# Causal grouped-query attention followed by a slot-routed mixture of experts

A Trainium2 kernel in raw Bass, and a series of changes to it. Each change is traced through the code, then its result is given.

The kernel runs its phases one after another (prepare, projection, attention, dispatch, experts, combine), each as a block of per-engine programs ordered by explicit semaphores. In `attend`, SP loads queries, keys and values per group, and the tensor engine forms row-maximum products and scores in a PSUM `ring` of seven banks. DVE reduces the maxima, which are transposed and written by SP into extra rows of `qs`; ones rows in `ks` then make the scores come out with the maximum subtracted. The scalar engine applies the exponential, Pool masks the diagonal blocks, and the tensor engine accumulates the products with the values in `acc`. SP, the vector engine and the tensor engine walk the step list built by `program(s)`, the scalar engine and Pool follow the same steps, and `bank_of`, `before` and `turn` supply the thresholds for bank reuse.

## The inputs

The reference program's inputs, by name, type and shape:

~~~text
L0_attn_x: float32 [4, 2048, 256]
L0_attn_wq: float32 [256, 256]
L0_attn_wk: float32 [64, 256]
L0_attn_wv: float32 [64, 256]
L0_attn_wo: float32 [256, 256]
L0_ffn_norm_g: float32 [256]
L0_ffn_norm_b: float32 [256]
L0_ffn_slot_g: float32 [256]
L0_ffn_slot_b: float32 [256]
L0_ffn_scale: float32 [1]
L0_ffn_slot_embeds: float32 [16, 64, 256]
L0_ffn_Wg: float32 [16, 256, 512]
L0_ffn_bg: float32 [16, 512]
L0_ffn_Wu: float32 [16, 256, 512]
L0_ffn_bu: float32 [16, 512]
L0_ffn_Wd: float32 [16, 512, 256]
L0_ffn_bd: float32 [16, 256]
~~~

## The kernel

This version passes the check below. Parts that the changes do not touch are left out, as marked.

~~~python
from contextlib import ExitStack
import concourse.bass as bass
from concourse import mybir
ALU = mybir.AluOpType
ACT = mybir.ActivationFunctionType
AX = mybir.AxisListType
F32 = mybir.dt.float32
BF16 = mybir.dt.bfloat16
F32R = mybir.dt.float32r
RMAX = bass.bass_isa.ReduceOp.max
P = 128
B, S, D = 4, 2048, 256
NH, NKV, HD = 16, 4, 16
GS = NH // NKV
E, SL, F = 16, 64, 512
NS = E * SL
DK = D // P
EPS = 1e-5
LOW = -3.0e38
TOK = B * S
CH = 512
TPC = CH // P
CPB = S // CH
NCH = TOK // CH
TPB = S // P
SB = NS // P
Q_PART = (0, 0, 1)
K_PART = (0, 1, 0)
KR = HD * len(Q_PART)
RG = 64
NRG = P // RG
HL = GS // NRG
VW = 32
class Alloc:
    def __init__(self, nc, ctx, tag):
        self.nc, self.ctx, self.tag = nc, ctx, tag
    def sb(self, name, shape, dt=F32):
        return self.ctx.enter_context(self.nc.sbuf_tensor(f"{self.tag}_{name}", shape, dt))
    def ps(self, name, shape, dt=F32):
        return self.ctx.enter_context(self.nc.psum_tensor(f"{self.tag}_{name}", shape, dt))
    def sem(self, name):
        return self.ctx.enter_context(self.nc.semaphore(f"{self.tag}_{name}"))
def wait_apart(eng, sem, value, passed):
    eng.wait_ge(sem, value)
    eng.sem_inc(passed, 1)
def prepare(nc, w, io):
    with ExitStack() as ctx:
# ... lines 48 to 60 left out
        NLOAD = 13
# ... lines 62 to 77 left out
        with nc.Block() as block:
# ... lines 79 to 96 left out
            @block.gpsimd
            def _(pool):
                nc.gpsimd.memset(w["power"][:], -0.5).then_inc(zeroed, 1)
                nc.gpsimd.memset(ident[:], 0.0).then_inc(zeroed, 1)
                pool.wait_ge(zeroed, 2)
                nc.gpsimd.affine_select(out=ident[:], in_=ident[:], compare_op=ALU.not_equal, fill=1.0, base=0,
                                        pattern=[[-1, P]], channel_multiplier=1).then_inc(made, 1)
                nc.gpsimd.memset(w["causal"][:], 0.0).then_inc(zeroed, 1)
                nc.gpsimd.memset(w["ones"][:].bitcast(F32), 1.0).then_inc(zeroed, 1)
                pool.wait_ge(zeroed, 4)
                tri = w["causal"][:, CH - P:CH]
                nc.gpsimd.affine_select(out=tri, in_=tri, compare_op=ALU.is_ge, fill=LOW, base=0,
                                        pattern=[[-1, P]], channel_multiplier=1).then_inc(made, 1)
                pool.wait_ge(step, 2 * SB)
                nc.gpsimd.tensor_scalar(rs[:], mv[:, :, 1], EPS, None, ALU.add).then_inc(made, 1)
                pool.wait_ge(made, 3)
                nc.gpsimd.tensor_tensor(rs[:], rs[:], w["power"][:], ALU.pow).then_inc(rooted, 1)
            @block.vector
            def _(dve):
                n = 0
                def after(ins):
                    nonlocal n
                    ins.then_inc(step, 1)
                    n += 1
# ... lines 121 to 160 left out
            def _(pe):
                pe.wait_ge(made, 2)
                pe.wait_ge(loaded, 16 * (NLOAD + 1))
                for i, (parts, dest, _) in enumerate(jobs):
                    if i == 6:
                        pe.wait_ge(scaled, SB)
                    if i >= 8:
                        pe.wait_ge(kept, i - 7)
                    for src, rows, col in parts:
                        last = nc.tensor.transpose(bank[:, i % 8, col:col + rows], src, ident[0:rows, 0:rows])
                    last.then_inc(turned, 1)
def project(nc, w, io, scr):
    with ExitStack() as ctx:
# ... lines 174 to 198 left out
        NOUT = 6
        LAST = NCH - 1
# ... lines 201 to 204 left out
        def steps(step, eng):
            step(0, 0, 0)
            step(1, 0, 1)
            with eng.Fori(1, NCH // 2 - 2) as j:
                for q in range(2):
                    step(2 * j + q, j, q)
            for i in range(NCH - 4, NCH):
                step(i, i // 2, i % 2)
        known = lambda i: isinstance(i, int)
        with nc.Block() as block:
            @block.sync
            def _(sp):
# ... lines 217 to 220 left out
                def chunk(i, j, q):
                    sp.wait_ge(y_ready, i * TPC + TPC)
                    sp.dma_start(scr["y"][i], y[:, q]).then_inc(out[q], 16)
                    wait_apart(sp, low_ready, 3 * i + 6, passed)
                    for m in range(2):
                        sp.dma_start(scr["q_out"][i, m], part[:, q, m].bitcast(F32)).then_inc(out[q], 16)
                    sp.dma_start(scr["k_out"][i], part[64:128, q, 2].bitcast(F32)).then_inc(out[q], 16)
                    sp.wait_ge(yT_kept, DK * i + 2 * DK)
                    sp.dma_start(scr["yT_out"][i], yT[:, q]).then_inc(out[q], 16)
                    sp.wait_ge(v_ready, i + 2)
                    sp.dma_start(scr["v_out"][i], v[:, q].rearrange("p g t c -> p (g t c)")).then_inc(out[q], 16)
# ... lines 232 to 237 left out
            def _(dve):
# ... lines 239 to 241 left out
                def stats(r, i, j, q):
# ... lines 243 to 249 left out
                    for t in range(TPC):
                        nc.vector.bn_stats(st[:, r, t, :], src[:, q, t]).then_inc(st_done[r], 1)
                    wait_apart(dve, st_done[r], i * 2 * TPC + TPC, passed)
                    for t in range(TPC):
                        nc.vector.bn_aggr(mv[:, r, q, t, :], st[:, r, t, :]).then_inc(st_done[r], 1)
# ... lines 255 to 266 left out
                def splits(i, q):
                    for s in range(3):
                        dve.wait_ge(high_ready, 3 * i + s + 1)
                        r = rows(s)
                        nc.vector.tensor_tensor(part[r, q, s, 1, :], pj[r, s, :], part[r, q, s, 0, :].bitcast(F32),
                                                ALU.subtract).then_inc(low_ready, 1)
                def step(i, j, q):
                    if not known(i) or i + 2 <= LAST:
                        stats(0, i + 2, j + 1, q)
                    if not known(i) or i + 1 <= LAST:
                        norm(0, i + 1, j + q, 1 - q)
                        stats(1, i + 1, j + q, 1 - q)
                    splits(i, q)
                    if not known(i) or i + 1 <= LAST:
                        norm(1, i + 1, j + q, 1 - q)
# ... lines 282 to 287 left out
            @block.gpsimd
            def _(pool):
                def roots(r, i, q):
                    wait_apart(pool, st_done[r], i * 2 * TPC + 2 * TPC, passed)
                    nc.gpsimd.tensor_scalar(rs[:, r, q], mv[:, r, q, :, 1], EPS, None, ALU.add).then_inc(eps_added[r], 1)
                    pool.wait_ge(eps_added[r], i + 1)
                    nc.gpsimd.tensor_tensor(rs[:, r, q], rs[:, r, q], w["power"][:, 0:TPC],
                                            ALU.pow).then_inc(rs_ready[r], 1)
                def step(i, j, q):
                    if not known(i) or i + 2 <= LAST:
                        roots(0, i + 2, q)
                    if not known(i) or i + 1 <= LAST:
                        roots(1, i + 1, 1 - q)
                roots(0, 0, 0)
                roots(0, 1, 1)
                roots(1, 0, 0)
                steps(step, pool)
            @block.scalar
            def _(act):
                act.wait_ge(v_ones, 1)
                def x_turned(i, j, q):
                    if not known(i) or i >= 2:
                        act.wait_ge(pj_ready, 3 * (i - 1))
                    for k in range(DK):
                        act.wait_ge(xT_ready, DK * i + k + 1)
                        nc.scalar.copy(xT[:, q, k, :], xTp[:, k, :]).then_inc(xT_kept, 1)
                    if not known(i) or i + 2 <= LAST:
                        act.wait_ge(xn_ready, i * TPC + 3 * TPC)
                        act.dma_start(x[:, q], io["x"][i + 2]).then_inc(x_in[q], 16)
                def values(i, q):
                    act.wait_ge(vp_ready, i + 2)
                    nc.scalar.copy(v[:, q, :, :, 0:HD],
                                   vp[:, :, 0:64].rearrange("p t (g d) -> p g t d", g=NKV)).then_inc(v_ready, 1)
                def step(i, j, q):
                    if not known(i) or i >= 1:
# ... lines 323 to 342 left out
            def _(pe):
                def turn_x(i, q):
                    pe.wait_ge(xn_ready, i * TPC + 3 * TPC)
                    for k in range(DK):
                        pe.wait_ge(xT_kept, DK * i + k + 1)
                        for t in range(TPC):
                            last = nc.tensor.transpose(xTp[:, k, t * P:(t + 1) * P], xn[:, q, t, k * P:(k + 1) * P],
                                                       idn[:])
                        last.then_inc(xT_ready, 1)
                def turn_y(i, q):
                    pe.wait_ge(y_ready, i * TPC + TPC)
                    for k in range(DK):
                        pe.wait_ge(yT_kept, DK * i + k + 1)
                        for t in range(TPC):
                            last = nc.tensor.transpose(yTp[:, k, t * P:(t + 1) * P], y[:, q, t, k * P:(k + 1) * P],
                                                       idn[:])
                        last.then_inc(yT_ready, 1)
                def products(i, q):
                    pe.wait_ge(xT_kept, DK * i + 2 * DK)
                    for s in range(3):
                        pe.wait_ge(low_ready, 3 * i + s + 1)
                        for k in range(DK):
                            lhsT = w["wqT"][:, k, s * P:(s + 1) * P] if s < 2 else w["wkvT"][:, k, :]
                            last = nc.tensor.matmul(pj[:, s, :], lhsT, xT[:, q, k, :], start=(k == 0),
                                                    stop=(k == DK - 1))
                        last.then_inc(pj_ready, 1)
                def turn_v(i):
                    pe.wait_ge(v_ready, i + 1)
                    wait_apart(pe, vT_ready, i + 1, passed)
                    for t in range(TPC):
                        last = nc.tensor.transpose(vp[:, t, 0:64], vT[:, t * P:(t + 1) * P], idn[0:64, 0:64])
                    last.then_inc(vp_ready, 1)
                def step(i, j, q):
                    if not known(i) or i >= 1:
                        turn_v(i - 1)
                    products(i, q)
                    if not known(i) or i + 1 <= LAST:
                        turn_x(i + 1, 1 - q)
                    turn_y(i, q)
                turn_x(0, 0)
                steps(step, pe)
                turn_v(LAST)
def attend(nc, w, scr):
    def chunk_units(c):
        full = [(c, kb) for kb in range(TPC * c)]
        diag = [(c, TPC * c + i) for i in range(TPC)]
        if c == 0:
            return [diag[i] for i in (0, 3, 1, 2)]
        n = len(full) + TPC
        at = [(2 * i + 1) * n // (2 * TPC) for i in range(TPC)]
        rest = iter(full)
        return [diag[at.index(k)] if k in at else next(rest) for k in range(n)]
    UNITS = [u for c in range(CPB) for u in chunk_units(c)]
    NU = len(UNITS)
    NBG = B * NKV
    STEPS = NBG * NU
    MAXES = [(c, h, t, j) for c in range(CPB) for t in range(TPC) for j in range(c + 1) for h in (1, 0, 3, 2)]
    NM = len(MAXES)
    MPS = NM // NU
    NBANK = 7
    LEAD = 20
    AV_LAG = 2
    C_LAG = 4
    ROWS = GS * TPC
    NPR = 4
    first = [u for u in range(NU) if u == 0 or UNITS[u - 1][0] != UNITS[u][0]]
    final = [u for u in range(NU) if u == NU - 1 or UNITS[u + 1][0] != UNITS[u][0]]
    on_diag = [u for u, (c, kb) in enumerate(UNITS) if kb >= TPC * c]
    last_max = [max(n for n, x in enumerate(MAXES) if x[0] == c) + 1 for c in range(CPB)]
    ALL_STEPS = range(-LEAD, STEPS + C_LAG + 1)
    def unit(n):
        c, kb = UNITS[n % NU]
        return n // NU, c, kb, max(0, kb - TPC * c) * P
    def maxes_of(s):
        lo = MPS * (s + LEAD)
        return [k for k in range(lo, lo + MPS) if k < NBG * NM]
    def m_events(s):
        lo, hi = MPS * (s + LEAD), MPS * (s + LEAD + 1)
        return [(bg, c) for bg in range(NBG) for c in range(CPB) if lo < bg * NM + last_max[c] <= hi]
    def c_events(s, lag):
        n = s - lag
        return [(n // NU, UNITS[n % NU][0])] if 0 <= n < STEPS and n % NU in final else []
    def program(s):
        xs = [("x", k) for k in maxes_of(s)]
        ev = [("m",) + e for e in m_events(s - 1)] + [("c",) + e for e in c_events(s, C_LAG)]
        if not 0 <= s < STEPS:
            st = [None] * GS
        else:
            st = [("s", s, h) for h in range(GS)]
        av = [("a", s - AV_LAG)] if 0 <= s - AV_LAG < STEPS else []
        xs = xs + [None] * (MPS - len(xs))
        out = [st[0], xs[0], st[1], xs[1]] + ev + [xs[2], st[2], st[3], xs[3]] + av
        return [e for e in out if e]
    fills = [e for s in ALL_STEPS for e in program(s) if e[0] != "a"]
    bank_of = {e: n % NBANK for n, e in enumerate(fills)}
    before = {e: fills[n - NBANK] for n, e in enumerate(fills) if n >= NBANK}
    turn = {e: n for n, e in enumerate(e for e in fills if e[0] != "s")}
    with ExitStack() as ctx:
        a = Alloc(nc, ctx, "att")
        passed = a.sem("passed")
        qs = a.sb("qs", [P, NKV, CPB, HL * CH], F32R)
        ks = a.sb("ks", [P, NKV, S], F32R)
        v = a.sb("v", [P, NKV, TPB, VW])
        pr = a.sb("pr", [P, NPR, GS, CH])
        junk = a.sb("junk", [P, 2, CH], BF16)
        mx = a.sb("mx", [P, 2, ROWS, CPB])
        nm = a.sb("nm", [P, ROWS])
        nml = a.sb("nml", [P, NRG, 2, HL * TPC], F32R)
        mrow = a.sb("mrow", [2 * ROWS, CPB, P], F32R)
        cT = a.sb("cT", [P, 2, CH])
        rz = a.sb("rz", [P, TPC, GS])
        cn = a.sb("cn", [P, CPB, TPC, GS * HD])
        ring = a.ps("ring", [P, NBANK, CH])
        acc = a.ps("acc", [P, CH])
        sem = a.sem
        loaded = [sem(f"loaded{g}") for g in range(NKV)]
        zeroed = [sem(f"zeroed{g}") for g in range(NKV)]
        m_rows = [sem(f"m_rows{c}") for c in range(CPB)]
        c_out = [sem(f"c_out{c}") for c in range(CPB)]
        (ones_set, sT_ready, exp_done, mask_done, pv_done, mb_ready, mb_used, m_step, nm_ready,
         cT_ready, rz_ready) = (
            sem(n) for n in ("ones_set", "sT_ready", "exp_done", "mask_done", "pv_done", "mb_ready",
                             "mb_used", "m_step", "nm_ready", "cT_ready", "rz_ready"))
        NLD = NRG * (len(Q_PART) + len(K_PART)) + 1
        def wait_bank(pe, e):
            if e in before:
                kind = before[e][0]
                if kind == "s":
                    _, n, h = before[e]
                    pe.wait_ge(exp_done, GS * n + h + 1)
                else:
                    pe.wait_ge(mb_used, turn[before[e]] + 1)
        with nc.Block() as block:
            @block.sync
            def _(sp):
                def load(b, g):
                    for j in range(len(Q_PART)):
                        for rg in range(NRG):
                            r = slice(RG * rg + HD * j, RG * rg + HD * (j + 1))
                            if b == 0 and HD * j >= 32:
                                sp.wait_ge(zeroed[g], 2 * NRG)
                            sp.dma_start(qs[r, g].bitcast(F32), scr["q_in"][b, Q_PART[j], g, rg]).then_inc(loaded[g], 16)
                            sp.dma_start(ks[r, g].bitcast(F32), scr["k_in"][b, K_PART[j], g]).then_inc(loaded[g], 16)
                    sp.dma_start(v[:, g].rearrange("p (c t) w -> p c (t w)", c=CPB),
                                 scr["v_in"][b, :, g]).then_inc(loaded[g], 16)
                for g in range(NKV):
                    load(0, g)
                    for rg in range(NRG):
                        for hl in range(2):
                            row = RG * rg + KR + hl
                            sp.dma_start(ks[row:row + 1, g, :].bitcast(F32),
                                         w["ones"][0:S // 64, :].bitcast(F32)).then_inc(ones_set, 16)
                for s in ALL_STEPS:
                    for e in program(s):
                        if e[0] == "m":
                            _, bg, c = e
                            sp.wait_ge(mb_used, turn[e] + 1)
                            for rg in range(NRG):
                                row = RG * rg + KR
                                sp.dma_start(qs[row:row + 2, bg % NKV, c, :].bitcast(F32),
                                             mrow[rg * ROWS:(rg + 1) * ROWS, c, :].bitcast(F32)).then_inc(m_rows[c], 16)
                        elif e[0] == "c":
                            _, bg, c = e
                            g = bg % NKV
                            sp.wait_ge(mb_used, turn[e] + 1)
                            sp.dma_start(scr["ctx_out"][bg // NKV, c, :, :, g * GS * HD:(g + 1) * GS * HD],
                                         cn[:, c]).then_inc(c_out[c], 16)
                    bg = (s - AV_LAG) // NU
                    if s >= NU and (s - AV_LAG) % NU == 0 and bg + NKV - 1 < NBG:
                        sp.wait_ge(pv_done, bg * NU)
                        load((bg - 1) // NKV + 1, (bg - 1) % NKV)
                for c in range(CPB):
                    sp.wait_ge(c_out[c], 16 * NBG)
            @block.gpsimd
            def _(pool):
                for g in range(1, NKV):
                    for rg in range(NRG):
                        r = slice(RG * rg + 32, RG * (rg + 1))
                        nc.gpsimd.memset(qs[r, g].bitcast(F32), 0.0).then_inc(zeroed[g], 1)
                        nc.gpsimd.memset(ks[r, g].bitcast(F32), 0.0).then_inc(zeroed[g], 1)
                for n in range(STEPS):
                    if n % NU in on_diag:
                        bg, c, kb, off = unit(n)
                        wait_apart(pool, exp_done, GS * n + GS, passed)
                        blk = pr[:, n % NPR, :, off:off + P]
                        nc.gpsimd.affine_select(out=blk, in_=blk, compare_op=ALU.is_ge, fill=0.0, base=0,
                                                pattern=[[0, GS], [1, P]],
                                                channel_multiplier=-1).then_inc(mask_done, 1)
            @block.scalar
            def _(act):
                for s in ALL_STEPS:
                    if 0 <= s < STEPS:
                        bg, c, kb, off = unit(s)
                        if s >= NPR:
                            act.wait_ge(pv_done, s - NPR + 1)
                        for h in range(GS):
                            act.wait_ge(sT_ready, GS * s + h + 1)
                            nc.scalar.activation(pr[:, s % NPR, h, off:CH], ring[:, bank_of["s", s, h], off:CH],
                                                 ACT.Exp, scale=float(HD) ** -0.5).then_inc(exp_done, 1)
                    for bg, c in c_events(s, AV_LAG):
                        m = bg * CPB + c
                        act.wait_ge(pv_done, s - AV_LAG + 1)
                        if m >= 2:
                            act.wait_ge(rz_ready, m - 1)
                        nc.scalar.copy(cT[:, c % 2, :], acc[:, :]).then_inc(cT_ready, 1)
            @block.vector
            def _(dve):
                for rg in range(NRG):
                    r = slice(RG * rg + 32, RG * (rg + 1))
                    nc.vector.memset(qs[r, 0].bitcast(F32), 0.0).then_inc(zeroed[0], 1)
                    nc.vector.memset(ks[r, 0].bitcast(F32), 0.0).then_inc(zeroed[0], 1)
                for s in ALL_STEPS:
                    for e in program(s):
                        if e[0] in ("s", "a"):
                            continue
                        n, bank = turn[e], bank_of[e]
                        if e[0] == "x":
                            c, h, t, j = MAXES[e[1] % NM]
                            r = (h % NRG * HL + h // NRG) * TPC + t
                            dst = mx[:, c % 2, r, j:j + 1]
                            if j < c:
                                dve.wait_ge(mb_ready, n + 1)
                                nc.vector.tensor_reduce(dst, ring[:, bank, :], AX.X, ALU.max).then_inc(mb_used, 1)
                            else:
                                wd = (t + 1) * P
                                if n >= 2:
                                    dve.wait_ge(mb_used, n - 1)
                                wait_apart(dve, mb_ready, n + 1, passed)
                                nc.vector.tensor_tensor_reduce(junk[:, h % 2, 0:wd], ring[:, bank, 0:wd],
                                                               w["causal"][:, CH - wd:CH], 1.0, LOW, ALU.add, ALU.max,
                                                               dst).then_inc(mb_used, 1)
                        elif e[0] == "m":
                            _, bg, c = e
                            dve.wait_ge(mb_ready, n + 1)
                            if bg >= 1:
                                dve.wait_ge(m_rows[c], 16 * NRG * bg)
                            nc.vector.tensor_copy(mrow[:, c, :], ring[0:2 * ROWS, bank, 0:P]).then_inc(mb_used, 1)
                        else:
                            _, bg, c = e
                            ct = ring[:, bank, :].rearrange("p (t h w) -> p t h w", t=TPC, h=GS)
                            dve.wait_ge(mb_ready, n + 1)
                            dve.wait_ge(mb_used, n)
                            nc.vector.reciprocal(rz[:, :, :], ct[:, :, :, HD]).then_inc(rz_ready, 1)
                            dve.wait_ge(rz_ready, bg * CPB + c + 1)
                            if bg >= 1:
                                dve.wait_ge(c_out[c], 16 * bg)
                            nc.vector.tensor_tensor(cn[:, c].rearrange("p t (h d) -> p t h d", h=GS),
                                                    ct[:, :, :, 0:HD],
                                                    rz[:, :, :].unsqueeze(3).to_broadcast([P, TPC, GS, HD]),
                                                    ALU.mult).then_inc(mb_used, 1)
                    for bg, c in m_events(s):
                        m = bg * CPB + c
                        dve.wait_ge(mb_used, turn["x", maxes_of(s)[-1]] + 1)
                        nc.vector.tensor_reduce(nm[:], mx[:, c % 2, :, 0:c + 1], AX.X, ALU.max,
                                                negate=True).then_inc(m_step, 1)
                        dve.wait_ge(m_step, 2 * m + 1)
                        by_group = nm[:].rearrange("p (r x) -> p r x", r=NRG)
                        nc.vector.tensor_copy(nml[:, :, 0, :], by_group).then_inc(m_step, 1)
                        dve.wait_ge(m_step, 2 * m + 2)
                        nc.vector.tensor_tensor(nml[:, :, 1, :], by_group, nml[:, :, 0, :].bitcast(F32),
                                                ALU.subtract).then_inc(nm_ready, 1)
            @block.tensor
            def _(pe):
                for s in ALL_STEPS:
                    for e in program(s):
                        if e[0] == "s":
                            _, n, h = e
                            bg, c, kb, off = unit(n)
                            g, rg, hf = bg % NKV, h % NRG, h // NRG
                            if h == 0 and n % NU in first:
                                if n < NBG:
                                    pe.wait_ge(ones_set, 16 * 2 * NRG * NKV)
                                pe.wait_ge(m_rows[c], 16 * NRG * (bg + 1))
                            wait_bank(pe, e)
                            r = slice(RG * rg, RG * (rg + 1))
                            nc.tensor.matmul(ring[:, bank_of[e], off:CH], ks[r, g, kb * P:(kb + 1) * P],
                                             qs[r, g, c, hf * CH + off:(hf + 1) * CH],
                                             start=True, stop=True).then_inc(sT_ready, 1)
                        elif e[0] == "x":
                            k = e[1]
                            bg, (c, h, t, j) = k // NM, MAXES[k % NM]
                            g = bg % NKV
                            if k % NM == 0:
                                pe.wait_ge(loaded[g], 16 * NLD * (bg // NKV + 1))
                            wait_bank(pe, e)
                            r = slice(RG * (h % NRG), RG * (h % NRG) + KR)
                            q0 = h // NRG * CH + t * P
                            wd = CH if j < c else (t + 1) * P
                            nc.tensor.matmul(ring[:, bank_of[e], 0:wd], qs[r, g, c, q0:q0 + P],
                                             ks[r, g, j * CH:j * CH + wd], start=True, stop=True).then_inc(mb_ready, 1)
                        elif e[0] == "m":
                            _, bg, c = e
                            wait_bank(pe, e)
                            pe.wait_ge(nm_ready, bg * CPB + c + 1)
                            nc.tensor.transpose(ring[0:2 * ROWS, bank_of[e], 0:P],
                                                nml[:].rearrange("p r a x -> p (r a x)").bitcast(F32),
                                                w["ident"][:]).then_inc(mb_ready, 1)
                        elif e[0] == "c":
                            _, bg, c = e
                            wait_bank(pe, e)
                            pe.wait_ge(cT_ready, bg * CPB + c + 1)
                            for t in range(TPC):
                                last = nc.tensor.transpose(ring[:, bank_of[e], t * P:(t + 1) * P],
                                                           cT[:, c % 2, t * P:(t + 1) * P], w["ident"][:])
                            last.then_inc(mb_ready, 1)
                        else:
                            n = e[1]
                            bg, c, kb, off = unit(n)
                            pe.wait_ge(exp_done, GS * n + GS)
                            if n % NU in on_diag:
                                pe.wait_ge(mask_done, bg * len(on_diag) + on_diag.index(n % NU) + 1)
                            if n % NU in first and bg + c > 0:
                                pe.wait_ge(cT_ready, bg * CPB + c)
                            for h in range(GS):
                                last = nc.tensor.matmul(acc[VW * h:VW * (h + 1), off:CH], v[:, bg % NKV, kb, :],
                                                        pr[:, n % NPR, h, off:CH], start=(n % NU in first),
                                                        stop=(n % NU in final), skip_group_check=True)
                            last.then_inc(pv_done, 1)
def dispatch(nc, w, scr):
    HB = SB // 2
    with ExitStack() as ctx:
        a = Alloc(nc, ctx, "dis")
        passed = a.sem("passed")
        yT = a.sb("yT", [P, 2, DK, CH])
        yTh, yTl = a.sb("yTh", [P, CPB, DK, CH], F32R), a.sb("yTl", [P, CPB, DK, CH], F32R)
        y = a.sb("y", [P, TPB, D + 2])
        lg = a.sb("lg", [P, TPB, NS])
# ... lines 670 to 679 left out
        sem = a.sem
        yT_in = [sem(f"yT_in{c}") for c in range(CPB)]
        y_in = [sem(f"y_in{c}") for c in range(CPB)]
        e_out0, e_out1, z_out, s_out = (sem(n) for n in ("e_out0", "e_out1", "z_out", "s_out"))
        e_out = [e_out0, e_out1]
        (ones_set, lp_ready, lg_ready, nr_ready, cm_done, ca_ready, e1_ready, d_ready, rz_ready, sl_ready, slT_ready, slT_kept) = (
            sem(n) for n in ("ones_set", "lp_ready", "lg_ready", "nr_ready", "cm_done", "ca_ready", "e1_ready",
                             "d_ready", "rz_ready", "sl_ready", "slT_ready",
                             "slT_kept"))
# ... lines 689 to 691 left out
        credits = [(slT_kept, DK * SB), (ca_ready, 2), (e_out0, 16), (e_out1, 16),
                   (z_out, 16), (s_out, 16 * 2 * SB), (lg_ready, 2), (sub_p, TPB), (sub_v, TPB), (d_free, 1)]
        bank = lambda s: (lp if s < HB else dp)[:, s % HB, :]
        with nc.Block() as block:
            @block.sync
            def _(sp):
                for s, n in credits:
                    sp.sem_inc(s, n)
                def slots_out(b):
                    for s in range(SB):
                        sp.wait_ge(slT_kept, DK * (b * SB + SB + s + 1))
                        for k in range(DK):
                            sp.dma_start(scr["slot_out"][b, s, k],
                                         slT[:, s % HB, k, :].rearrange("p (e j) -> p e j", e=2)).then_inc(s_out, 16)
                def load_y(b, c, first):
                    if not first:
                        sp.wait_ge(d_free, 2 * TPB * (b - 1) + TPB + TPC * c + TPC + 1)
                    sp.dma_start(y[:, TPC * c:TPC * (c + 1), 0:D], scr["y_in"][b, c]).then_inc(y_in[c], 16)
                def batch(b, first):
                    for c in range(CPB):
                        if not (first and c < 2):
                            sp.wait_ge(yT_split, b * CPB + c - 1)
                        sp.dma_start(yT[:, c % 2], scr["yT_in"][b, c]).then_inc(yT_in[c], 16)
                    for c in range(CPB):
                        load_y(b, c, first)
                    if not first:
# ... lines 718 to 731 left out
            def _(act):
                with act.Fori(0, B) as b:
# ... lines 734 to 747 left out
                    for n in range(2 * TPB):
                        hf, t = divmod(n, TPB)
                        act.wait_ge(sub_v if t % 2 else sub_p, (b + 1) * TPB + hf * (TPB // 2) + t // 2 + 1)
                        cols = lg[:, t, hf * 512:(hf + 1) * 512]
                        nc.scalar.activation(cols, cols, ACT.Exp).then_inc(d_ready, 1)
# ... lines 753 to 763 left out
            def _(dve):
                nc.vector.memset(y[:, :, D:D + 2], 1.0).then_inc(ones_set, 1)
                def less_max(b, hf, t):
                    h = slice(hf * 512, (hf + 1) * 512)
                    dve.wait_ge(ca_ready, 2 * b + hf + 3)
                    dve.wait_ge(e1_ready, b * TPB + t + 1)
                    nc.vector.tensor_tensor(lg[:, t, h], lg[:, t, h], ca[:, h], ALU.subtract).then_inc(sub_v, 1)
# ... lines 771 to 799 left out
            @block.gpsimd
            def _(pool):
                with pool.Fori(0, B) as b:
                    pool.wait_ge(lg_ready, b * TPB + 2)
                    for c in range(CPB):
                        wait_apart(pool, yT_in[c], 16 * b + 16, passed)
                        nc.gpsimd.tensor_copy(yTh[:, c], yT[:, c % 2]).then_inc(yT_high, 1)
                        pool.wait_ge(yT_high, b * CPB + c + 1)
                        nc.gpsimd.tensor_tensor(yTl[:, c], yT[:, c % 2], yTh[:, c].bitcast(F32),
                                                ALU.subtract).then_inc(yT_split, 1)
                    pool.wait_ge(sub_v, (b + 1) * TPB)
                    for hf in range(2):
                        h = slice(hf * 512, (hf + 1) * 512)
                        pool.wait_ge(sub_p, (b + 1) * TPB + hf * (TPB // 2))
                        wait_apart(pool, cm_done, b * TPB + TPB, passed)
                        nc.gpsimd.partition_all_reduce(ca[:, h], cm[:, h], P, RMAX).then_inc(ca_ready, 1)
                        pool.wait_ge(ca_ready, 2 * b + hf + 3)
                        for t in range(0, TPB, 2):
                            pool.wait_ge(e1_ready, b * TPB + t + 1)
                            nc.gpsimd.tensor_tensor(lg[:, t, h], lg[:, t, h], ca[:, h],
                                                    ALU.subtract).then_inc(sub_p, 1)
            @block.tensor
            def _(pe):
                pe.wait_ge(ones_set, 1)
                with pe.Fori(0, B) as b:
                    pe.wait_ge(slT_kept, DK * (b * SB + HB))
                    for t in range(TPB):
                        if t % TPC == 0:
                            pe.wait_ge(yT_split, b * CPB + t // TPC + 1)
                        pe.wait_ge(lg_ready, b * TPB + t + 1)
                        for h in range(2):
# ... lines 831 to 842 left out
                    def turn(hf):
                        for s in range(hf * HB, (hf + 1) * HB):
                            pe.wait_ge(sl_ready, b * SB + s + 1)
                            for k in range(DK):
                                last = nc.tensor.transpose(bank(s)[:, k * P:(k + 1) * P], sl[:, s % HB, k * P:(k + 1) * P],
                                                           w["ident"][:])
                            last.then_inc(slT_ready, 1)
# ... lines 850 to 860 left out
def experts(nc, w, io, scr):
    FB = F // P
    RB = B * SL // P
    NB = 4
    NGU, NDN = 3, 2
# ... lines 866 to 886 left out
                def load_gu(e):
                    q = e % NB
                    if e >= NB:
                        sp.wait_ge(gu_ready, 2 * (e - NB) + 2)
                    for dst, src in ((sl[:, q], scr["slot_in"][e]), (wg[:, q], io["Wg"][e]), (wu[:, q], io["Wu"][e])):
                        sp.dma_start(dst, src).then_inc(gu_in[q], 16)
                def load_down(e):
                    q = e % NB
                    if e >= NB:
                        sp.wait_ge(o_ready, e - NB + 1)
                        sp.wait_ge(eo_ready, RB * (e - NB + 1))
                    for dst, src in ((wd[:, q], io["Wd"][e]), (bd[:, q], io["bd"][e].partition_broadcast(P))):
                        sp.dma_start(dst, src).then_inc(down_in[q], 16)
                def store(e):
                    sp.wait_ge(eo_ready, RB * (e + 1))
                    for b in range(B):
                        r = slice(SL * (b % 2), SL * (b % 2) + SL)
                        sp.dma_start(scr["eo_out"][e, b], eo[r, e % 2, b // 2, :]).then_inc(out[e % 2], 16)
# ... lines 905 to 916 left out
            def _(act):
                for e in range(E):
                    for f in range(FB):
                        act.wait_ge(gu_ready, 2 * e + f // 2 + 1)
                        if e >= 2:
                            act.wait_ge(h_ready, FB * (e - 2) + f + 1)
                        nc.scalar.activation(gate[:, e % 2, f, :], gp[:, f, :], ACT.Gelu,
                                             bias=w["bgT"][:, f, e:e + 1]).then_inc(gate_ready, 1)
            @block.vector
            def _(dve):
                def hidden(e):
                    if e >= 2:
                        dve.wait_ge(o_ready, e - 1)
                    for f in range(FB):
                        dve.wait_ge(gate_ready, FB * e + f + 1)
                        nc.vector.scalar_tensor_tensor(out=h[:, e % 2, f, :], in0=up[:, f, :],
                                                       scalar=w["buT"][:, f, e:e + 1], in1=gate[:, e % 2, f, :],
                                                       op0=ALU.add, op1=ALU.mult).then_inc(h_ready, 1)
                def output(e):
                    dve.wait_ge(o_ready, e + 1)
                    dve.wait_ge(down_in[e % NB], 16 * NDN * (e // NB + 1))
                    if e >= 2:
                        dve.wait_ge(out[e % 2], 16 * B * (e // 2))
                    for r in range(RB):
                        nc.vector.tensor_tensor(eo[:, e % 2, r, :], op[:, e % 2, r, :], bd[:, e % NB, :],
                                                ALU.add).then_inc(eo_ready, 1)
# ... lines 943 to 961 left out
                def down(e):
                    pe.wait_ge(down_in[e % NB], 16 * NDN * (e // NB + 1))
                    pe.wait_ge(h_ready, FB * e + FB)
                    if e >= 2:
                        pe.wait_ge(eo_ready, RB * (e - 1))
                    for r in range(RB):
                        for f in range(FB):
                            last = nc.tensor.matmul(op[:, e % 2, r, :], h[:, e % 2, f, r * P:(r + 1) * P],
                                                    wd[:, e % NB, f, :], start=(f == 0), stop=(f == FB - 1))
                    last.then_inc(o_ready, 1)
# ... lines 972 to 976 left out
def combine(nc, w, io, scr):
    NB = 4
    with ExitStack() as ctx:
# ... lines 980 to 1005 left out
        with nc.Block() as block:
# ... lines 1007 to 1024 left out
                def store(b, t):
                    act.wait_ge(o_ready, b * TPB + t + 1 + NB)
                    act.dma_start(io["out_tile"][b, t], o[:, t % 2]).then_inc(out[t % 2], 16)
# ... lines 1028 to 1081 left out
            @block.gpsimd
            def _(pool):
                nc.gpsimd.tensor_copy(woh[:], w["woT"][:]).then_inc(wo_high, 1)
                pool.wait_ge(wo_high, 1)
                nc.gpsimd.tensor_tensor(wol[:], w["woT"][:], woh[:].bitcast(F32), ALU.subtract).then_inc(wo_split, 1)
                for b in range(B):
                    pool.wait_ge(eo_in[b], 16)
                    nc.gpsimd.tensor_copy(eoh[:, b], eo[:, b]).then_inc(eo_high, 1)
                    pool.wait_ge(eo_high, b + 1)
                    nc.gpsimd.tensor_tensor(eol[:, b], eo[:, b], eoh[:, b].bitcast(F32),
                                            ALU.subtract).then_inc(eo_split, 1)
# ... lines 1093 to 1129 left out
def block_kernel(nc, x, wq, wk, wv, wo, norm_g, norm_b, slot_g, slot_b, scale, slot_embeds,
                 Wg, bg, Wu, bu, Wd, bd, out):
    def dram(name, shape, dt=F32):
        return nc.dram_tensor(name, shape, dt, kind="Internal").ap()
# ... lines 1134 to 1184 left out
_INS = ['L0_attn_x', 'L0_attn_wq', 'L0_attn_wk', 'L0_attn_wv', 'L0_attn_wo', 'L0_ffn_norm_g', 'L0_ffn_norm_b',
        'L0_ffn_slot_g', 'L0_ffn_slot_b', 'L0_ffn_scale', 'L0_ffn_slot_embeds', 'L0_ffn_Wg', 'L0_ffn_bg',
        'L0_ffn_Wu', 'L0_ffn_bu', 'L0_ffn_Wd', 'L0_ffn_bd']
_OUTS = [((B, S, D), 'float32')]
def kernel(**inputs):
# ... lines 1190 to 1195 left out
    for name in _INS:
        a = _np.ascontiguousarray(inputs[name])
        arrays[f"in_{name}_dram"] = a
        args.append(nc.dram_tensor(f"in_{name}_dram", a.shape, _mybir.dt.from_np(a.dtype), kind="ExternalInput").ap())
    for i, (shape, dtype) in enumerate(_OUTS):
        dt = _mybir.dt.from_np(_np.dtype(dtype))
        args.append(nc.dram_tensor(f"out_{i}_dram", shape, dt, kind="ExternalOutput").ap())
# ... lines 1203 to 1207 left out
~~~

## The check

Each version is built for the chip and then run in the instruction-level simulator with its race detector on. The run must end, and the outputs must be finite and agree with the reference within bounds. A version can fail by a data race (a PSUM bank conflict among them), a semaphore race, a deadlock, NaN or inf, wrong values, a read of memory that it has not written, or a refusal by the build. The simulator fills memory that was never written with NaN and refuses most reads of bytes that still belong to an earlier tile.

## Change 1, to the kernel above

~~~diff
--- before.py
+++ after.py
@@ -396,7 +396,17 @@
     NU = len(UNITS)
     NBG = B * NKV
     STEPS = NBG * NU
-    MAXES = [(c, h, t, j) for c in range(CPB) for t in range(TPC) for j in range(c + 1) for h in (1, 0, 3, 2)]
+    def chunk_maxes(c, rg):
+        heads = [h for h in range(GS) if h % NRG == rg]
+        full = [(c, h, t, j) for t in range(TPC) for h in heads for j in range(c)]
+        diag = [(c, h, t, c) for t in (3, 0, 2, 1) for h in heads]
+        if rg == 0:
+            diag = diag[len(diag) // 2:] + diag[:len(diag) // 2]
+        n = len(full) + len(diag)
+        at = {(2 * i + 1) * n // (2 * len(diag)) for i in range(len(diag))}
+        full, diag = iter(full), iter(diag)
+        return [next(diag) if k in at else next(full) for k in range(n)]
+    MAXES = [x for c in range(CPB) for pair in zip(chunk_maxes(c, 1), chunk_maxes(c, 0)) for x in pair]
     NM = len(MAXES)
     MPS = NM // NU
     NBANK = 7
@@ -485,14 +495,17 @@
                             sp.dma_start(ks[r, g].bitcast(F32), scr["k_in"][b, K_PART[j], g]).then_inc(loaded[g], 16)
                     sp.dma_start(v[:, g].rearrange("p (c t) w -> p c (t w)", c=CPB),
                                  scr["v_in"][b, :, g]).then_inc(loaded[g], 16)
-                for g in range(NKV):
+                def load_first(g):
                     load(0, g)
                     for rg in range(NRG):
                         for hl in range(2):
                             row = RG * rg + KR + hl
                             sp.dma_start(ks[row:row + 1, g, :].bitcast(F32),
                                          w["ones"][0:S // 64, :].bitcast(F32)).then_inc(ones_set, 16)
+                load_first(0)
                 for s in ALL_STEPS:
+                    if s >= 0 and s % NU == (0 if s < NU else NU // 2) and s // NU + 1 < NKV:
+                        load_first(s // NU + 1)
                     for e in program(s):
                         if e[0] == "m":
                             _, bg, c = e
@@ -520,6 +533,8 @@
                         r = slice(RG * rg + 32, RG * (rg + 1))
                         nc.gpsimd.memset(qs[r, g].bitcast(F32), 0.0).then_inc(zeroed[g], 1)
                         nc.gpsimd.memset(ks[r, g].bitcast(F32), 0.0).then_inc(zeroed[g], 1)
+                for g in range(1, NKV):
+                    pool.wait_ge(zeroed[g], 2 * NRG)
                 for n in range(STEPS):
                     if n % NU in on_diag:
                         bg, c, kb, off = unit(n)
@@ -611,7 +626,7 @@
                             g, rg, hf = bg % NKV, h % NRG, h // NRG
                             if h == 0 and n % NU in first:
                                 if n < NBG:
-                                    pe.wait_ge(ones_set, 16 * 2 * NRG * NKV)
+                                    pe.wait_ge(ones_set, 16 * 2 * NRG * (g + 1))
                                 pe.wait_ge(m_rows[c], 16 * NRG * (bg + 1))
                             wait_bank(pe, e)
                             r = slice(RG * rg, RG * (rg + 1))
~~~

The change reorders `MAXES`, moves the first loads of groups 1 to 3 from before the step loop into it, adds Pool waits on `zeroed`, and lowers the `ones_set` threshold to a per-group count. Two things are to be checked: whether the tensor engine waits for each group's ones rows in `ks` before its first scores, and whether SP reaches each `load_first` without waiting on work that needs it.

`first` is 0, 4, 12 and 24 and `NBG` is 16, so `if n < NBG:` holds only at steps 0, 4 and 12, all with `g` 0. The threshold there is 64, the four ones transfers of group 0. `load_first(1)` runs at `s` 0 and raises the same `ones_set` from 64 to 128. Before it SP waits only for the maxima of chunks 0 and 1 and for `zeroed[0]` and `zeroed[1]`; no line holds it until the tensor engine has passed its step 0 wait. The Trainium skill (DMA: Bandwidth & Descriptors) says that a later transfer's early engine completions can fill a shared count. So 64 does not identify group 0's transfers: a semaphore race, harmful on a chip too.

A second fault lies at steps 40, 80 and 120, where groups 1 to 3 wait for no ones at all; step 0 comes first.

The calls at `s` 0, 60 and 100 stand no later than their groups' maxima, which start at 20, 60 and 100. SP's earlier waits concern earlier programs, so no circle forms.

Verdict: it fails with a semaphore race.

Result: the version failed with a semaphore race.

~~~text
SemaphoreRace: PE (I-17124) waits for semaphore $151 att_ones_set >= 64, which can be met by SP (I-1550) (incremented it to 16), SP (I-1551) (incremented it to 32), SP (I-1552) (incremented it to 48), SP (I-1553) (incremented it to 64) and also by SP (I-1575) (incremented it to 80), SP (I-1576) (incremented it to 96), SP (I-1577) (incremented it to 112), SP (I-1578) (incremented it to 128): on hardware the wait may pass after either.
~~~

## Change 2, to the kernel above

~~~diff
--- before.py
+++ after.py
@@ -400,7 +400,8 @@
     NM = len(MAXES)
     MPS = NM // NU
     NBANK = 7
-    LEAD = 20
+    LEAD = 22
+    M_LAG = 2
     AV_LAG = 2
     C_LAG = 4
     ROWS = GS * TPC
~~~

The change raises `LEAD` from 20 to 22, so row maxima run two steps further ahead of the scores, and defines a constant `M_LAG`. Two things are to be checked: whether `mrow` and the `qs` max rows keep each chunk's values until their readers finish under the `m_rows` counts, and whether `bank_of`, `before` and `turn` still order every reuse of a `ring` bank.

DVE writes `mrow[:, c, :]` behind `dve.wait_ge(m_rows[c], 16 * NRG * bg)`. Each event adds 32 to its chunk's own semaphore, so 32·`bg` means that the previous group's two transfers have left `mrow`. The events now fall at steps 40·`bg` -18, -10, +2 and +18; the scores start at +0, +4, +12 and +24, behind `pe.wait_ge(m_rows[c], 16 * NRG * (bg + 1))`. A `qs` row pair is rewritten for `bg` + 4 only after `mb_used` counts a transpose issued behind all scores of `bg`. Matmuls complete in program order, as the Trainium skill (TensorE: Matmul & The Clock Gate) states, so those readers have finished.

`fills` is rebuilt over `range(-22, 645)`. Ahead of the first score stand 88 maxima and 2 transposes, so that score is fill 90, in bank 6. It replaces fill 83, a maximum of turn 83, and waits for `mb_used` 84. Fill 97, a maximum, replaces that score and waits for `exp_done` 1. DVE and the scalar engine consume in the same order, so each threshold names the bank's last reader. `M_LAG` is read by no line of `attend`.

Verdict: it passes the check.

Result: the version passed the check.

## Change 3, to the kernel above

~~~diff
--- before.py
+++ after.py
@@ -396,7 +396,17 @@
     NU = len(UNITS)
     NBG = B * NKV
     STEPS = NBG * NU
-    MAXES = [(c, h, t, j) for c in range(CPB) for t in range(TPC) for j in range(c + 1) for h in (1, 0, 3, 2)]
+    def chunk_maxes(c, rg):
+        heads = [h for h in range(GS) if h % NRG == rg]
+        full = [(c, h, t, j) for t in range(TPC) for h in heads for j in range(c)]
+        diag = [(c, h, t, c) for t in (3, 0, 2, 1) for h in heads]
+        if rg == 0:
+            diag = diag[len(diag) // 2:] + diag[:len(diag) // 2]
+        n = len(full) + len(diag)
+        at = {(2 * i + 1) * n // (2 * len(diag)) for i in range(len(diag))}
+        full, diag = iter(full), iter(diag)
+        return [next(diag) if k in at else next(full) for k in range(n)]
+    MAXES = [x for c in range(CPB) for pair in zip(chunk_maxes(c, 1), chunk_maxes(c, 0)) for x in pair]
     NM = len(MAXES)
     MPS = NM // NU
     NBANK = 7
@@ -405,6 +415,7 @@
     C_LAG = 4
     ROWS = GS * TPC
     NPR = 4
+    FIRST_LOADS = {0: 1, 20: 2, 60: 3}
     first = [u for u in range(NU) if u == 0 or UNITS[u - 1][0] != UNITS[u][0]]
     final = [u for u in range(NU) if u == NU - 1 or UNITS[u + 1][0] != UNITS[u][0]]
     on_diag = [u for u, (c, kb) in enumerate(UNITS) if kb >= TPC * c]
@@ -459,9 +470,10 @@
         zeroed = [sem(f"zeroed{g}") for g in range(NKV)]
         m_rows = [sem(f"m_rows{c}") for c in range(CPB)]
         c_out = [sem(f"c_out{c}") for c in range(CPB)]
-        (ones_set, sT_ready, exp_done, mask_done, pv_done, mb_ready, mb_used, m_step, nm_ready,
+        ones_set = [sem(f"ones_set{g}") for g in range(NKV)]
+        (sT_ready, exp_done, mask_done, pv_done, mb_ready, mb_used, m_step, nm_ready,
          cT_ready, rz_ready) = (
-            sem(n) for n in ("ones_set", "sT_ready", "exp_done", "mask_done", "pv_done", "mb_ready",
+            sem(n) for n in ("sT_ready", "exp_done", "mask_done", "pv_done", "mb_ready",
                              "mb_used", "m_step", "nm_ready", "cT_ready", "rz_ready"))
         NLD = NRG * (len(Q_PART) + len(K_PART)) + 1
         def wait_bank(pe, e):
@@ -485,7 +497,7 @@
                             sp.dma_start(ks[r, g].bitcast(F32), scr["k_in"][b, K_PART[j], g]).then_inc(loaded[g], 16)
                     sp.dma_start(v[:, g].rearrange("p (c t) w -> p c (t w)", c=CPB),
                                  scr["v_in"][b, :, g]).then_inc(loaded[g], 16)
-                for g in range(NKV):
+                def load_first(g):
                     load(0, g)
                     for rg in range(NRG):
                         for hl in range(2):
@@ -611,7 +623,7 @@
                             g, rg, hf = bg % NKV, h % NRG, h // NRG
                             if h == 0 and n % NU in first:
                                 if n < NBG:
-                                    pe.wait_ge(ones_set, 16 * 2 * NRG * NKV)
+                                    pe.wait_ge(ones_set[g], 16 * 2 * NRG)
                                 pe.wait_ge(m_rows[c], 16 * NRG * (bg + 1))
                             wait_bank(pe, e)
                             r = slice(RG * rg, RG * (rg + 1))
~~~

The change reorders `MAXES`, turns the loop of first loads into a function `load_first`, defines `FIRST_LOADS`, and makes `ones_set` a list indexed by group in the tensor engine's wait. Two things are to be checked: whether batch 0 of every group is loaded so that the waits on `loaded[g]` can end, and whether the wait under `n < NBG` covers every group's ones rows in `ks`.

Batch 0 was loaded by the loop over `g`, which is now the body of `def load_first(g):`. No line of `attend` calls that function or reads `FIRST_LOADS`. Each group therefore misses its 13 transfers, and `loaded[0]` stays at 0. Before product `k` 0 the tensor engine waits for `loaded[0]` to reach 208, so it issues nothing. DVE waits for `mb_ready` 1 and leaves `mb_used` at 0. SP goes straight into its step loop; at step -16, 18 maxima precede the event of chunk 0, so SP waits for `mb_used` 19. Its only other `load` call first runs at step 42 behind `pv_done` 40. SP waits on DVE, DVE on the tensor engine, and the tensor engine on a load that SP cannot reach: a deadlock.

The test `n < NBG` is true at steps 0, 4 and 12, all in group 0, so only `ones_set[0]` is awaited. Steps 40, 80 and 120, the first scores of groups 1 to 3, have no wait for their ones rows. That second fault is never reached, because the tensor engine stops at its first wait.

Verdict: it deadlocks.

Result: the version deadlocked.

~~~text
DeadlockException: Deadlock detected!
simulate(): machine quiescent with 52 timeline(s) still parked — deadlock:
  core 0 I-1536: parked on SemWait { wait: SyncWait { sync_type: semaphore, id: 160, ant_name: Some("att_mb_used"), wait_mode: sem_ge_imm, wait_value: Some(19), wait_reg: None }, receive_overhead_ns: 0 }
  core 0 I-16884: parked on DeviceAcquire { device: Engine { engine: PE, component: WAIT_STAGE }, role: OTHER, parts: DeviceParts { mask: 65535, mode: 0 } }
  core 0 I-16884: parked on SemWait { wait: SyncWait { sync_type: semaphore, id: 135, ant_name: Some("att_loaded0"), wait_mode: sem_ge_imm, wait_value: Some(208), wait_reg: None }, receive_overhead_ns: 29 }
  core 0 I-16885: parked on DeviceAcquire { device: Engine { engine: PE, component: WAIT_STAGE }, role: OTHER, parts: DeviceParts { mask: 65535, mode: 0 } }
[cut]
~~~

## Change 4, to the kernel above

~~~diff
--- before.py
+++ after.py
@@ -396,7 +396,17 @@
     NU = len(UNITS)
     NBG = B * NKV
     STEPS = NBG * NU
-    MAXES = [(c, h, t, j) for c in range(CPB) for t in range(TPC) for j in range(c + 1) for h in (1, 0, 3, 2)]
+    def chunk_maxes(c, rg):
+        heads = [h for h in range(GS) if h % NRG == rg]
+        full = [(c, h, t, j) for t in range(TPC) for h in heads for j in range(c)]
+        diag = [(c, h, t, c) for t in (3, 0, 2, 1) for h in heads]
+        if rg == 0:
+            diag = diag[len(diag) // 2:] + diag[:len(diag) // 2]
+        n = len(full) + len(diag)
+        at = {(2 * i + 1) * n // (2 * len(diag)) for i in range(len(diag))}
+        full, diag = iter(full), iter(diag)
+        return [next(diag) if k in at else next(full) for k in range(n)]
+    MAXES = [x for c in range(CPB) for pair in zip(chunk_maxes(c, 1), chunk_maxes(c, 0)) for x in pair]
     NM = len(MAXES)
     MPS = NM // NU
     NBANK = 7
@@ -405,6 +415,7 @@
     C_LAG = 4
     ROWS = GS * TPC
     NPR = 4
+    FIRST_LOADS = {0: 1, 20: 2, 60: 3}
     first = [u for u in range(NU) if u == 0 or UNITS[u - 1][0] != UNITS[u][0]]
     final = [u for u in range(NU) if u == NU - 1 or UNITS[u + 1][0] != UNITS[u][0]]
     on_diag = [u for u, (c, kb) in enumerate(UNITS) if kb >= TPC * c]
@@ -459,9 +470,10 @@
         zeroed = [sem(f"zeroed{g}") for g in range(NKV)]
         m_rows = [sem(f"m_rows{c}") for c in range(CPB)]
         c_out = [sem(f"c_out{c}") for c in range(CPB)]
-        (ones_set, sT_ready, exp_done, mask_done, pv_done, mb_ready, mb_used, m_step, nm_ready,
+        ones_set = [sem(f"ones_set{g}") for g in range(NKV)]
+        (sT_ready, exp_done, mask_done, pv_done, mb_ready, mb_used, m_step, nm_ready,
          cT_ready, rz_ready) = (
-            sem(n) for n in ("ones_set", "sT_ready", "exp_done", "mask_done", "pv_done", "mb_ready",
+            sem(n) for n in ("sT_ready", "exp_done", "mask_done", "pv_done", "mb_ready",
                              "mb_used", "m_step", "nm_ready", "cT_ready", "rz_ready"))
         NLD = NRG * (len(Q_PART) + len(K_PART)) + 1
         def wait_bank(pe, e):
@@ -485,14 +497,17 @@
                             sp.dma_start(ks[r, g].bitcast(F32), scr["k_in"][b, K_PART[j], g]).then_inc(loaded[g], 16)
                     sp.dma_start(v[:, g].rearrange("p (c t) w -> p c (t w)", c=CPB),
                                  scr["v_in"][b, :, g]).then_inc(loaded[g], 16)
-                for g in range(NKV):
+                def load_first(g):
                     load(0, g)
                     for rg in range(NRG):
                         for hl in range(2):
                             row = RG * rg + KR + hl
                             sp.dma_start(ks[row:row + 1, g, :].bitcast(F32),
-                                         w["ones"][0:S // 64, :].bitcast(F32)).then_inc(ones_set, 16)
+                                         w["ones"][0:S // 64, :].bitcast(F32)).then_inc(ones_set[g], 16)
+                load_first(0)
                 for s in ALL_STEPS:
+                    if s in FIRST_LOADS:
+                        load_first(FIRST_LOADS[s])
                     for e in program(s):
                         if e[0] == "m":
                             _, bg, c = e
@@ -520,6 +535,8 @@
                         r = slice(RG * rg + 32, RG * (rg + 1))
                         nc.gpsimd.memset(qs[r, g].bitcast(F32), 0.0).then_inc(zeroed[g], 1)
                         nc.gpsimd.memset(ks[r, g].bitcast(F32), 0.0).then_inc(zeroed[g], 1)
+                for g in range(1, NKV):
+                    pool.wait_ge(zeroed[g], 2 * NRG)
                 for n in range(STEPS):
                     if n % NU in on_diag:
                         bg, c, kb, off = unit(n)
@@ -610,8 +627,8 @@
                             bg, c, kb, off = unit(n)
                             g, rg, hf = bg % NKV, h % NRG, h // NRG
                             if h == 0 and n % NU in first:
-                                if n < NBG:
-                                    pe.wait_ge(ones_set, 16 * 2 * NRG * NKV)
+                                if bg < NKV and c == 0:
+                                    pe.wait_ge(ones_set[g], 16 * 2 * NRG)
                                 pe.wait_ge(m_rows[c], 16 * NRG * (bg + 1))
                             wait_bank(pe, e)
                             r = slice(RG * rg, RG * (rg + 1))
~~~

The change reorders `MAXES`, issues the first loads of groups 1 to 3 inside SP's step loop by `FIRST_LOADS`, gives each group its own `ones_set`, and adds Pool waits on `zeroed`. Two things are to be checked: whether SP reaches each `load_first` without waiting on work that needs that load, and whether each group's first scores wait for its ones rows through `ones_set[g]`.

`load_first(0)` stands before the loop, and `FIRST_LOADS` places groups 1, 2 and 3 at `s` 0, 20 and 60. Maxima of group `g` start at step 40·`g` - 20, that is 20, 60 and 100, where the tensor engine waits for `loaded[g]` 208. Every `mb_used` wait that SP passes earlier belongs to an event in a program before the load's step; up to `s` 60 these events are of groups 0 and 1 only. The `pv_done` 40 at step 42 needs groups 0 and 1 alone. Inside `load`, `zeroed[g]` reaches 4 from four Pool memsets that wait for nothing. SP therefore reaches each load without needing it.

Each `load_first` issues four ones transfers, 64 increments on `ones_set[g]`, and no other line raises that semaphore. The wait `16 * 2 * NRG` is 64 and runs under `bg < NKV and c == 0`, so at steps 0, 40, 80 and 120, ahead of the first score. Later batches load rows 0 to 47 of each 64-row group, and the maxima go into `qs`, so the ones in rows 48 and 49 of `ks` persist.

The new `MAXES` keeps `c` outermost with 16, 32, 48 and 64 entries, so `last_max` is unchanged. Its diagonal entries come in pairs of an odd and an even head, so two users of one `junk` half stay at least two entries apart, as the wait for `mb_used` `n` - 1 needs. Pool's added waits follow all its memsets and precede its first select.

Verdict: it passes the check.

Result: the version passed the check.
